# A change to a kernel

A Trainium2 kernel in raw Bass. Each change is traced through the code before it is run; then its result is given, and at the end why.

## The inputs

From the reference program:

~~~python
kernel_name = 'mk_prb_d1_jaxref_r4_11364c'
_drawn_inputs = setup_inputs
def setup_inputs(seed: int=0):
    np.random.seed(seed)
    _w = jnp.asarray
    def _L0_attn_setup():
        import jax, jax.numpy as jnp
        import numpy as np
        DIM = 256
        HEADS = 16
        HEAD_DIM = DIM // HEADS
        B, S = (4, 1024)
        key = jax.random.key(seed)
        ks = jax.random.split(key, 8)
        sc = 1.0 / np.sqrt(DIM)
        return {'x': jax.random.normal(ks[0], (B, S, DIM), dtype=jnp.float32), 'Wq': jax.random.normal(ks[1], (DIM, DIM), dtype=jnp.float32) * sc, 'Wk': jax.random.normal(ks[2], (DIM, DIM), dtype=jnp.float32) * sc, 'Wv': jax.random.normal(ks[3], (DIM, DIM), dtype=jnp.float32) * sc, 'Wp': jax.random.normal(ks[4], (DIM, DIM), dtype=jnp.float32) * sc, 'bp': jnp.zeros((DIM,), dtype=jnp.float32), 'conv_w': jax.random.normal(ks[5], (DIM, 3), dtype=jnp.float32) * (1.0 / np.sqrt(3.0)), 'conv_b': jnp.zeros((DIM,), dtype=jnp.float32)}
    _L0_attn_in = _L0_attn_setup()
    def _L0_ffn_setup():
        import jax, jax.numpy as jnp
        import numpy as np
        DIM = 256
        HIDDEN = 768
        SCALE = 1.0 / 127.0
        def _dequant(w_int, dtype):
            return w_int.astype(dtype) * jnp.asarray(SCALE, dtype)
        key = jax.random.key(seed)
        k_x, k_g, k_u, k_d = jax.random.split(key, 4)
        x = jax.random.normal(k_x, (4, 512, DIM), dtype=jnp.float32)
        w_gate = jax.random.randint(k_g, (HIDDEN, DIM), -127, 128, dtype=jnp.int32)
        w_up = jax.random.randint(k_u, (HIDDEN, DIM), -127, 128, dtype=jnp.int32)
        w_down = jax.random.randint(k_d, (DIM, HIDDEN), -127, 128, dtype=jnp.int32)
        return {'x': x, 'w_gate': w_gate, 'w_up': w_up, 'w_down': w_down}
    _L0_ffn_in = _L0_ffn_setup()
    _d = {'L0_attn_x': _L0_attn_in['x'], 'L0_attn_Wq': _L0_attn_in['Wq'], 'L0_attn_Wk': _L0_attn_in['Wk'], 'L0_attn_Wv': _L0_attn_in['Wv'], 'L0_attn_Wp': _L0_attn_in['Wp'], 'L0_attn_bp': _L0_attn_in['bp'], 'L0_attn_conv_w': _L0_attn_in['conv_w'], 'L0_attn_conv_b': _L0_attn_in['conv_b'], 'L0_ffn_w_gate': _L0_ffn_in['w_gate'], 'L0_ffn_w_up': _L0_ffn_in['w_up'], 'L0_ffn_w_down': _L0_ffn_in['w_down']}
    _x0 = _d['L0_attn_x']
    _d['L0_attn_x'] = jax.random.normal(jax.random.fold_in(jax.random.key(seed), 1), (8, 1024, 256), dtype=_x0.dtype)
    del _x0
    return _d
def setup_inputs(seed=0):
    import zlib
    import numpy as np
    out = dict(_drawn_inputs(seed))
    spreads = {'L0_attn_bp': (0.0, 2.0), 'L0_attn_conv_b': (0.0, 2.0)}
    factors = {'L0_attn_Wq': 64.0,
     'L0_attn_Wk': 64.0,
     'L0_attn_Wv': 64.0,
     'L0_attn_Wp': 8.0,
     'L0_attn_conv_w': 8.0}
    for name, (base, spread) in spreads.items():
        noise = np.random.default_rng([zlib.crc32(name.encode()), seed]).standard_normal(out[name].shape)
        drawn = base * np.exp(spread * noise) if base else spread * noise
        out[name] = jnp.asarray(drawn.astype(out[name].dtype))
    for name, factor in factors.items():
        out[name] = (out[name] * factor).astype(out[name].dtype)
    return out
~~~

## The kernel

This version passes the check below. Parts that the changes do not touch are left out, as marked.

~~~python
from contextlib import ExitStack
import concourse.bass as bass
from concourse import mybir
ALU = mybir.AluOpType
ACT = mybir.ActivationFunctionType
AX = mybir.AxisListType
F32 = mybir.dt.float32
F16 = mybir.dt.float16
I32 = mybir.dt.int32
P = 128
CHUNK = 512
TILES = CHUNK // P
PAIR = 2 * P
BANK = 512
HEADS = 16
EPS = 1e-5
FFN_SCALE = 1.0 / 127.0
EXPONENT = 0x7F800000
EXACT_INT = 2048.0
# ... lines 20 to 26 stand in the diff
    NB, S, D = x.shape
    HID = wgT.shape[1]
    KT = D // P
    J = HID // P
    HPB = HEADS // KT
    HD = D // HEADS
    CB = S // CHUNK
    AW = P + HPB
    VW = P + 1
    assert CB == 2 and KT == 2 and TILES == 4 and KT * D == BANK and KT * PAIR == BANK
    x_v = x.rearrange("b (c i p) d -> (b c) p i d", c=CB, p=P)
    out_v = out.rearrange("b (c i p) d -> (b c) p i d", c=CB, p=P)
    def at(b, c, per_step, k):
        return b * (CB * per_step) + (c * per_step + k)
    with ExitStack() as ctx:
        def sb(name, shape, dt=F32):
            return ctx.enter_context(nc.sbuf_tensor(name, shape, dt))
        def sem(name):
            return ctx.enter_context(nc.semaphore(name))
# ... lines 46 to 48 left out
        kv_w = [sb(f"kv_w{h}", [P, KT, 2 * D], F16) for h in "hl"]
        q_w = [sb(f"q_w{h}", [P, KT, D], F16) for h in "hl"]
# ... lines 51 to 59 left out
        ident = sb("ident", [P, P])
# ... lines 61 to 77 left out
        x_in = sb("x_in", [P, CB, TILES, D])
        bn_raw = sb("bn_raw", [P, CB, TILES, 6])
        ln_tmp = sb("ln_tmp", [P, 5, TILES])
        neg_mean = sb("neg_mean", [P, CB, TILES])
        var_eps = sb("var_eps", [P, CB, TILES])
        rstd = sb("rstd", [P, CB, TILES])
# ... lines 84 to 91 stand in the diff
        k_sb = sb("k_sb", [P, TILES, D])
        v_sb = sb("v_sb", [P, TILES, KT, VW])
        q_neg = sb("q_neg", [P, KT, CHUNK])
        q_exp = sb("q_exp", [P, KT, CHUNK])
        q_relu = sb("q_relu", [P, KT, CHUNK])
        q_sb = sb("q_sb", [P, CB, KT, CHUNK])
        state = sb("state", [P, KT, AW])
        den = sb("den", [P, TILES, KT, HPB])
        rden = sb("rden", [P, TILES, KT, HPB])
        attn = sb("attn", [P, TILES, D])
        local = sb("local", [P, KT, S])
        tap_part = sb("tap_part", [P, KT, CHUNK])
        y = sb("y", [P, KT, CHUNK])
        yh = sb("yh", [P, KT, CHUNK], F16)
        yl = sb("yl", [P, KT, CHUNK], F16)
        act_g = sb("act_g", [P, 2, CHUNK])
        hid = sb("hid", [P, 2, CHUNK])
        hh = sb("hh", [P, J, CHUNK], F16)
        hl = sb("hl", [P, J, CHUNK], F16)
        res = sb("res", [P, CB, TILES, D])
        out_sb = sb("out_sb", [P, CB, TILES, D])
        ps = ctx.enter_context(nc.psum_tensor("ps", [P, 8, BANK], F32))
        def gate_bank(j):
            return 2 * ((j + 1) % 2)
        RING = [4, 5, 7]
        STATE = 6
# ... lines 118 to 125 stand in the diff
        LAST_DOWN = [4, 5]
        def halves(bank):
            return ps[:, bank, :].rearrange("p (k n) -> p k n", k=2)
        w_in = {n: sem(f"w{n}_loaded") for n in ["q", "k", "v", "p", "g", "u", "d"]}
        small_in = sem("small_loaded")
        consts = sem("consts_made")
        ones_made = sem("ones_made")
        maxed = [sem(f"group{g}_maxed") for g in range(len(GROUPS))]
        reduced = [sem(f"group{g}_reduced") for g in range(len(GROUPS))]
        scaled = [sem(f"group{g}_scaled") for g in range(len(GROUPS))]
        small_op = sem("scale_steps")
        k_hi, v_hi, kv_lo, q_hi, q_lo = sem("k_hi"), sem("v_hi"), sem("kv_lo"), sem("q_hi"), sem("q_lo")
        p_hi, p_lo, d_hi, d_lo = sem("p_hi"), sem("p_lo"), sem("d_hi"), sem("d_lo")
        gate_up_hi, gate_up_lo = sem("gate_up_hi"), sem("gate_up_lo")
        gate_up_seen, down_seen = sem("gate_up_wide_seen"), sem("down_wide_seen")
        taps_made = sem("taps_made")
        x_loaded = [sem(f"x_loaded{c}") for c in range(CB)]
        out_stored = [sem(f"out_stored{c}") for c in range(CB)]
# ... lines 144 to 150 stand in the diff
        k_flipped, q_flipped, q_read = sem("k_flipped"), sem("q_flipped"), sem("q_read")
        qkv_done, den_kept, den_inv, attn_ready = sem("qkv_done"), sem("den_kept"), sem("den_inv"), sem("attn_ready")
        yT_done, y_ready, yh_ready, yl_ready = sem("yT_done"), sem("y_ready"), sem("yh_ready"), sem("yl_ready")
        wp_done, out_ready = sem("wp_done"), sem("out_ready")
        gu_done, silu_ready, hid_ready = sem("gu_done"), sem("silu_ready"), sem("hid_ready")
        hh_ready, hl_ready, down_done, res_ready = sem("hh_ready"), sem("hl_ready"), sem("down_done"), sem("res_ready")
        tap_scaled = sem("tap_scaled")
        mid_tap, left_tap, conv_done = sem("mid_tap"), sem("left_tap"), sem("conv_done")
# ... lines 159 to 168 left out
        def _(sp):
            def load_weights(n, w, raw):
                sp.dma_start(raw, w.rearrange("(k p) n -> p k n", p=P)).then_inc(w_in[n], 16)
            def ffn_rows(n, w):
                return ffn_raw[n][:, :].rearrange("p (k n) -> p k n", n=w.shape[1])
            sp.dma_start(x_in[:, 0, :, :], x_v[0]).then_inc(x_loaded[0], 16)
# ... lines 175 to 177 left out
            sp.dma_start(bp_sb[:, :], bp.rearrange("(o n) -> o n", o=1).broadcast_to([P, D])).then_inc(small_in, 16)
            sp.dma_start(x_in[:, 1, :, :], x_v[1]).then_inc(x_loaded[1], 16)
            load_weights("d", wdT, ffn_rows("d", wdT))
            load_weights("p", wpT, w_raw["p"][:, :, :])
            sp.dma_start(cw_raw[:, :, :], conv_w.rearrange("(k p) t -> p k t", p=P)).then_inc(small_in, 16)
            sp.dma_start(cb_raw[:, :], conv_b.rearrange("(k p) -> p k", p=P),
                         allow_slow_non_contiguous=True).then_inc(small_in, 16)
# ... lines 185 to 198 stand in the diff
            for c in range(CB):
                sp.wait_ge(out_stored[c], 16 * NB)
        @block.gpsimd
        def _(pool):
            def add_bias(b, c):
                nc.gpsimd.tensor_tensor(xb[:, c, :, :], x_in[:, c, :, :],
                                        bp_sb[:, :].unsqueeze(1).broadcast_to([P, TILES, D]),
                                        ALU.add).then_inc(xb_ready, 1)
            def normalise(c, i):
                return nc.gpsimd.tensor_scalar(xn[:, i, :], x_in[:, c, i, :], neg_mean[:, c, i:i + 1],
                                               rstd[:, c, i:i + 1], ALU.add, ALU.mult)
            def layernorm(b, c):
# ... lines 211 to 222 stand in the diff
                                               bass.bass_isa.ReduceOp.max).then_inc(reduced[g], 1)
            nc.gpsimd.memset(half[:, :], -0.5).then_inc(consts, 1)
            nc.gpsimd.memset(ident[:, :], 0.0).then_inc(consts, 1)
            nc.gpsimd.memset(head_mask[:, :], 1.0).then_inc(consts, 1)
            nc.gpsimd.memset(v_sb[:, :, :, P:VW], 1.0).then_inc(ones_made, 1)
            nc.gpsimd.memset(xT[:, 0, :, 0:1], 0.0).then_inc(ones_made, 1)
            nc.gpsimd.memset(xT[:, 1, :, CHUNK + 1:CHUNK + 2], 0.0).then_inc(ones_made, 1)
            pool.wait_ge(consts, 3)
            nc.gpsimd.affine_select(out=ident[:, :], in_=ident[:, :], compare_op=ALU.not_equal, fill=1.0,
# ... lines 232 to 235 left out
            pool.wait_ge(consts, 5)
            nc.gpsimd.affine_select(out=hm, in_=hm, compare_op=ALU.is_ge, fill=0.0, base=HD - 1,
                                    pattern=[[HD, HPB], [0, HD]], channel_multiplier=-1).then_inc(consts, 1)
# ... lines 239 to 256 stand in the diff
            for side, done, before in ((0, left_tap, mid_tap), (2, conv_done, left_tap)):
                for k in range(KT):
                    pool.wait_ge(before, at(NB - 1, 1, KT, k + 1))
                    nc.gpsimd.tensor_scalar(tap_part[:, k, :], xT[:, 1, k, side:side + CHUNK],
                                            cw[:, k, side:side + 1], None, ALU.mult).then_inc(tap_scaled, 1)
                    pool.wait_ge(tap_scaled, side // 2 * KT + k + 1)
                    here = local[:, k, CHUNK:S]
# ... lines 264 to 280 stand in the diff
            def high(dst, src, name, done):
# ... lines 282 to 290 stand in the diff
                    if not (isinstance(b, int) and b == 0):
                        act.wait_ge(y_ready, at(b - 1, c, 2, 2))
                    elif c == 0:
                        act.wait_ge(taps_made, 2)
                nc.scalar.activation(local[:, k, c * CHUNK:(c + 1) * CHUNK], xT[:, c, k, 1:1 + CHUNK],
                                     ACT.Identity, scale=cw[:, k, 1:2], bias=cb[:, k:k + 1]).then_inc(mid_tap, 1)
            def y_high(b, c, p):
                cols = slice(p * PAIR, (p + 1) * PAIR)
                act.wait_ge(y_ready, at(b, c, 2, p + 1))
                nc.scalar.activation(yh[:, :, cols], y[:, :, cols], ACT.Copy).then_inc(yh_ready, 1)
            def step(b, c, attend, ahead):
                past = not (isinstance(b, int) and b == 0 and c == 0)
                def key_parts(p):
                    bank = 2 * p
                    act.wait_ge(kv_done, at(b, c, 2, p + 1))
                    if past:
# ... lines 307 to 315 left out
                    for i in range(2):
                        ins = nc.scalar.activation(v_sb[:, 2 * p + i, :, 0:P],
                                                   ps[:, bank + i, D:2 * D].rearrange("p (k n) -> p k n", k=KT),
                                                   ACT.Copy)
                    ins.then_inc(v_ready, 1)
# ... lines 321 to 323 left out
                def query_parts():
                    act.wait_ge(q_done, at(b, c, 1, 1))
                    if past:
                        act.wait_ge(q_ready, at(b, c - 1, 1, 1))
                    nc.scalar.activation(q_neg[:, :, :], ps[:, 0:2, :], ACT.Relu, scale=q_flip).then_inc(q_flipped, 1)
                    nc.scalar.activation(q_relu[:, :, :], ps[:, 0:2, :], ACT.Relu, scale=q_down).then_inc(q_read, 1)
                    act.wait_ge(q_flipped, at(b, c, 1, 1))
                    nc.scalar.activation(q_exp[:, :, :], q_neg[:, :, :], ACT.Exp, scale=-1.0).then_inc(q_parts, 1)
                def silu(j):
                    act.wait_ge(gu_done, at(b, c, J, j + 1))
                    if past or j >= 2:
                        act.wait_ge(hid_ready, at(b, c, J, j - 1))
                    nc.scalar.activation(act_g[:, j % 2, :], ps[:, gate_bank(j), :], ACT.Silu,
                                         scale=silu_in).then_inc(silu_ready, 1)
                def hidden_high(j):
                    act.wait_ge(hid_ready, at(b, c, J, j + 1))
                    if past and j == 0:
# ... lines 341 to 347 stand in the diff
                key_parts(1)
                query_parts()
                if attend:
# ... lines 351 to 353 left out
                for j in range(J):
                    silu(j)
                    if j == 5 and past and not attend:
                        high(p_w[0][:, :, :], w_raw["p"][:, :, :], "p", p_hi)
                    if j == D_HIGH and not past:
# ... lines 359 to 370 stand in the diff
                        y_high(b, ac, 0)
                        y_high(b, ac, 1)
            run(act, step)
        @block.vector
        def _(dve):
            def stats(b, c):
                dve.wait_ge(x_loaded[c], (b + 1) * 16)
                for i in range(TILES):
# ... lines 379 to 381 left out
                dve.wait_ge(bn_seen, at(b, c, TILES, TILES))
                nc.vector.tensor_tensor(apart, even[:, :, 1], odd[:, :, 1], ALU.subtract)
                nc.vector.tensor_tensor(spread, even[:, :, 2], odd[:, :, 2], ALU.add)
                nc.vector.tensor_tensor(total, even[:, :, 1], odd[:, :, 1], ALU.add).then_inc(bn_merged, 1)
# ... lines 386 to 390 left out
                nc.vector.scalar_tensor_tensor(out=var, in0=spread, scalar=1.0 / D, in1=square, op0=ALU.mult,
                                               op1=ALU.add).then_inc(bn_var, 1)
# ... lines 393 to 403 stand in the diff
                ins.then_inc(small_op, 1)
                dve.wait_ge(small_op, ops[0])
# ... lines 406 to 413 left out
            def maximum(n, src, dims):
                g = [n in names for names in GROUPS].index(True)
                nc.vector.tensor_reduce(col(maxima, n), src, dims, ALU.max,
# ... lines 417 to 423 left out
            def low(dst, src, name, hi, halved, n, done):
                dve.wait_ge(halved, n)
                nc.vector.scalar_tensor_tensor(out=dst, in0=src, scalar=col(scale_up, name), in1=hi, op0=ALU.mult,
                                               op1=ALU.subtract).then_inc(done, 1)
# ... lines 428 to 438 left out
            powers(0)
            feature_scales("k", k_flip, k_down).then_inc(scaled[0], 1)
# ... lines 441 to 449 stand in the diff
            low(q_w[1][:, :, :], w_raw["q"][:, :, :], "q", q_w[0][:, :, :], q_hi, 1, q_lo)
            def gate_up_scales():
# ... lines 452 to 497 left out
            def normalise(b, c, p, banks):
                tiles = (2 * p, 2 * p + 1)
                src = {i: ps[:, banks[i], 0:KT * AW].rearrange("p (k n) -> p k n", k=KT) for i in tiles}
                for i in tiles:
                    dve.wait_ge(qkv_done, at(b, c, TILES, i + 1))
                    nc.vector.tensor_scalar(den[:, i, :, :], src[i][:, :, P:AW], 1e-6, None,
                                            ALU.max).then_inc(den_kept, 1)
                for i in tiles:
                    dve.wait_ge(den_kept, at(b, c, TILES, i + 1))
                    nc.vector.reciprocal(rden[:, i, :, :], den[:, i, :, :]).then_inc(den_inv, 1)
                for i in tiles:
                    dve.wait_ge(den_inv, at(b, c, TILES, i + 1))
                    nc.vector.tensor_tensor(attn[:, i, :].rearrange("p (k h e) -> p k h e", k=KT, h=HPB),
                                            src[i][:, :, 0:P].rearrange("p k (h e) -> p k h e", h=HPB),
                                            rden[:, i, :, :].unsqueeze(3).broadcast_to([P, KT, HPB, HD]),
                                            ALU.mult).then_inc(attn_ready, 1)
            def put_y(b, c, p, banks):
                cols = slice(p * PAIR, (p + 1) * PAIR)
                dve.wait_ge(yT_done, at(b, c, 2, p + 1))
                if p == 0:
                    dve.wait_ge(conv_done, at(b, c, KT, KT))
# ... lines 519 to 521 left out
                nc.vector.scalar_tensor_tensor(out=y[:, :, cols], in0=halves(banks[p]), scalar=attn_to_y,
                                               in1=local[:, :, c * CHUNK + p * PAIR:c * CHUNK + (p + 1) * PAIR],
                                               op0=ALU.mult, op1=ALU.add).then_inc(y_ready, 1)
            def y_low(b, c, p):
                cols = slice(p * PAIR, (p + 1) * PAIR)
                dve.wait_ge(yh_ready, at(b, c, 2, p + 1))
                nc.vector.tensor_tensor(yl[:, :, cols], y[:, :, cols], yh[:, :, cols],
                                        ALU.subtract).then_inc(yl_ready, 1)
            def output(b, c, p, banks):
                dve.wait_ge(wp_done, at(b, c, 2, p + 1))
                dve.wait_ge(res_ready, at(b, c, 2, p + 1))
                if not (isinstance(b, int) and b == 0):
                    dve.wait_ge(out_stored[c], b * 16)
                nc.vector.scalar_tensor_tensor(out=out_sb[:, c, 2 * p:2 * p + 2, :], in0=halves(banks[p]),
                                               scalar=y_down, in1=res[:, c, 2 * p:2 * p + 2, :],
                                               op0=ALU.mult, op1=ALU.add).then_inc(out_ready, 1)
            def tap(b, c, k, side):
# ... lines 539 to 541 left out
                nc.vector.scalar_tensor_tensor(out=here, in0=xT[:, c, k, side:side + CHUNK],
                                               scalar=cw[:, k, side:side + 1], in1=here,
                                               op0=ALU.mult, op1=ALU.add).then_inc(done, 1)
            def step(b, c, attend, ahead):
                past = not (isinstance(b, int) and b == 0 and c == 0)
                nb, ncx = (b, 1) if c == 0 else (b + 1, 0)
                if past:
                    pb, pc = (b, 0) if c == 1 else (b - 1, 1)
                def put_k(p):
# ... lines 551 to 553 left out
                    nc.vector.tensor_tensor(k_sb[:, 2 * p:2 * p + 2, :], k_exp[:, p, :, :], k_relu[:, p, :, :],
                                            ALU.add).then_inc(k_ready, 1)
                def put_q():
                    dve.wait_ge(q_parts, at(b, c, 1, 1))
                    nc.vector.tensor_tensor(q_sb[:, c, :, :], q_exp[:, :, :], q_relu[:, :, :],
                                            ALU.add).then_inc(q_ready, 1)
                def put_state():
                    dve.wait_ge(acc_done, at(b, c, 2, 2))
                    acc = halves(STATE)
                    for k in range(KT):
                        nc.vector.tensor_tensor(state[:, k, 0:P], acc[:, k, 0:P], head_mask[:, :], ALU.mult)
                        ins = nc.vector.tensor_scalar(state[:, k, P:AW], head_mask[:, 0:P:HD],
                                                      acc[:, k, P:P + 1], None, ALU.mult)
                    ins.then_inc(state_ready, 1)
                def hidden(j):
                    dve.wait_ge(silu_ready, at(b, c, J, j + 1))
                    if past or j >= 2:
                        dve.wait_ge(hl_ready, at(b, c, J, j - 1))
                    nc.vector.scalar_tensor_tensor(out=hid[:, j % 2, :], in0=act_g[:, j % 2, :], scalar=h_mul,
                                                   in1=ps[:, gate_bank(j) + 1, :], op0=ALU.mult,
                                                   op1=ALU.mult).then_inc(hid_ready, 1)
                def hidden_low(j):
                    dve.wait_ge(hh_ready, at(b, c, J, j + 1))
                    nc.vector.tensor_tensor(hl[:, j, :], hid[:, j % 2, :], hh[:, j, :],
                                            ALU.subtract).then_inc(hl_ready, 1)
# ... lines 579 to 584 stand in the diff
                if past and not attend:
                    weight_maximum("p")
                if past:
                    tap(pb, pc, 0, 0)
                    tap(pb, pc, 1, 0)
                if attend:
                    if ahead:
                        stats(nb, ncx)
                    normalise(b - 1, c, 0, QKV)
                put_k(0)
                if not past:
                    gate_up_scales()
                    gate_up_high("g", g_w)
                if past:
                    tap(pb, pc, 0, 2)
                if attend:
                    normalise(b - 1, c, 1, QKV)
                if past:
                    tap(pb, pc, 1, 2)
                put_k(1)
                if not past:
                    gate_up_high("u", u_w)
                    stats(nb, ncx)
                if attend:
# ... lines 609 to 612 left out
                elif past:
                    stats(nb, ncx)
                put_q()
                if not past:
                    gate_up_low_halves()
# ... lines 618 to 625 stand in the diff
                            put_state()
                        if j == 1 and not past:
                            late_maxima()
                        if j == 2 and not past:
# ... lines 630 to 645 stand in the diff
                    hidden(0)
                    hidden(1)
                    hidden_low(0)
# ... lines 649 to 651 left out
                    output(b - 1, c, 0, WP)
                    hidden(3)
                    hidden_low(2)
                    output(b - 1, c, 1, WP)
                    normalise(b, 0, 0, LAST_QKV[0])
                    hidden(4)
                    normalise(b, 0, 1, LAST_QKV[0])
# ... lines 659 to 671 left out
                    output(b, 0, 0, LAST_WP[0])
                    output(b, 0, 1, LAST_WP[0])
# ... lines 674 to 676 left out
                    output(b, 1, 0, LAST_WP[1])
                    output(b, 1, 1, LAST_WP[1])
# ... lines 679 to 683 left out
                step(b, 0, True, True)
                step(b, 1, True, True)
            step(NB - 1, 0, True, True)
# ... lines 687 to 711 stand in the diff
                    for k in range(KT):
                        ins = nc.tensor.matmul(dst, stat(s, k), mov(m, k), start=(n == 0 and k == 0),
                                               stop=(n == len(TERMS) - 1 and k == KT - 1))
# ... lines 715 to 723 stand in the diff
                    pe.wait_ge(state_ready, b + 1)
                    pe.wait_ge(q_ready, at(b, c, 1, 1))
                for k in range(KT):
                    ins = nc.tensor.matmul(ps[:, banks[i], k * AW:(k + 1) * AW], q_sb[:, c, k, i * P:(i + 1) * P],
                                           state[:, k, :], start=True, stop=True)
                ins.then_inc(qkv_done, 1)
            def transpose_attn(b, c, p, banks):
                pe.wait_ge(attn_ready, at(b, c, TILES, 2 * p + 2))
                for i in range(2):
                    for k in range(KT):
                        ins = nc.tensor.transpose(ps[:, banks[p], k * PAIR + i * P:k * PAIR + (i + 1) * P],
                                                  attn[:, 2 * p + i, k * P:(k + 1) * P], ident[:, :])
                ins.then_inc(yT_done, 1)
            def project_y(b, c, p, banks):
                pe.wait_ge(yl_ready, at(b, c, 2, p + 1))
                for i in range(2):
                    t = slice((2 * p + i) * P, (2 * p + i + 1) * P)
                    ins = three(ps[:, banks[p], i * D:(i + 1) * D], lambda s, k: (yh, yl)[s][:, k, t],
                                lambda m, k: p_w[m][:, k, :])
                ins.then_inc(wp_done, 1)
            def step(b, c, attend, ahead):
                zero = isinstance(b, int) and b == 0
# ... lines 746 to 752 stand in the diff
                    if past and p == 0:
                        pe.wait_ge(hid_ready, at(b, c - 1, J, J))
                    elif past:
# ... lines 756 to 768 stand in the diff
                def accumulate(p):
                    pe.wait_ge(k_ready, at(b, c, 2, p + 1))
                    pe.wait_ge(v_ready, at(b, c, 2, p + 1))
                    if c == 0 and p == 0 and not zero:
                        pe.wait_ge(state_ready, b)
                    for i in (2 * p, 2 * p + 1):
                        for k in range(KT):
                            ins = nc.tensor.matmul(ps[:, STATE, k * D:k * D + VW], k_sb[:, i, k * P:(k + 1) * P],
                                                   v_sb[:, i, k, :], start=(c == 0 and i == 0 and k == 0),
                                                   stop=(c == CB - 1 and i == TILES - 1), skip_group_check=True)
                    ins.then_inc(acc_done, 1)
                def project_q():
                    pe.wait_ge(v_ready, at(b, c, 2, 1))
                    if zero and c == 0:
# ... lines 783 to 790 stand in the diff
                        pe.wait_ge(v_ready, at(b, c, 2, 2))
                    elif j == 1:
                        pe.wait_ge(q_read, at(b, c, 1, 1))
# ... lines 794 to 813 stand in the diff
                        for i in range(2):
                            t = slice((2 * p + i) * P, (2 * p + i + 1) * P)
                            ins = nc.tensor.matmul(ps[:, banks[p], i * D:(i + 1) * D], h[:, j, t], w[:, j, :],
                                                   start=start and i == 0, stop=stop, skip_group_check=True)
                        return ins
                    for j in range(J):
                        if p == 0:
                            pe.wait_ge(hh_ready, at(b, c, J, j + 1))
                        both(hh, d_w[0], j, start=(j == 0))
                    with pe.If(is_wide["down"]):
                        pe.wait_ge(d_lo, 1)
                        for j in range(J):
                            both(hh, d_w[1], j)
                    for j in range(J):
                        if p == 0:
                            pe.wait_ge(hl_ready, at(b, c, J, j + 1))
                        ins = both(hl, d_w[0], j, stop=(j == J - 1))
# ... lines 831 to 839 stand in the diff
                    pe.wait_ge(res_ready, at(b, c - 1, 2, 2))
                    query(b - 1, c, 2, QKV)
                    pe.wait_ge(attn_ready, at(b - 1, c, TILES, 1))
                    query(b - 1, c, 3, QKV)
                project_q()
                if attend:
# ... lines 846 to 849 left out
                if not past:
# ... lines 851 to 855 left out
                if attend:
                    if isinstance(b, int) and b == 1 and c == 0:
                        pe.wait_ge(p_hi, 1)
                        pe.wait_ge(p_lo, 1)
                    project_y(b - 1, c, 0, WP)
                if ahead:
                    for j in range(2, J):
# ... lines 863 to 877 stand in the diff
                    gate_up(2)
                    project_y(b - 1, c, 1, WP)
                    gate_up(3)
                    pe.wait_ge(y_ready, at(b - 1, c, 2, 2))
                    query(b, first, 0, LAST_QKV[0])
                    query(b, first, 1, LAST_QKV[0])
                    gate_up(4)
                    pe.wait_ge(out_ready, at(b - 1, c, 2, 1))
                    query(b, first, 2, LAST_QKV[0])
                    pe.wait_ge(out_ready, at(b - 1, c, 2, 2))
                    query(b, first, 3, LAST_QKV[0])
                    gate_up(5)
                    transpose_attn(b, first, 0, LAST_YT[0])
                    transpose_attn(b, first, 1, LAST_YT[0])
                    pe.wait_ge(hid_ready, at(b, c, J, 5))
# ... lines 893 to 895 left out
                    pe.wait_ge(hid_ready, at(b, c, J, J))
# ... lines 897 to 927 left out
~~~

## The check

Each version is built for the chip and then run in the instruction-level simulator with its race detector on. The run must end, and the outputs must be finite and agree with the reference within bounds. A version can fail by a data race, a semaphore race, a deadlock, NaN or inf, wrong values, a read of memory that it has not written, or a refusal by the build. The simulator fills memory that was never written with NaN and refuses most reads of bytes that still belong to an earlier tile.

## Change 1, to the kernel above

~~~diff
--- before.py
+++ after.py
@@ -20,7 +20,8 @@
 X_UP = 2.0 ** 10
 W_UP = 2.0 ** 14
 H_DOWN = 2.0 ** -20
-WARM_UP = 22
+WARM_UP = 40
+X_HIGH, X_LOW = 2, 2
 D_HIGH = 4
 TINY = 2.0 ** -96
 def build(nc, x, wqT, wkT, wvT, wpT, bp, conv_w, conv_b, wgT, wuT, wdT, out):
@@ -84,8 +85,10 @@
         xn = sb("xn", [P, TILES, D])
         xb = sb("xb", [P, CB, TILES, D])
         xT = sb("xT", [P, CB, KT, CHUNK + 2])
-        xh = sb("xh", [P, CB, KT, CHUNK], F16)
-        xl = sb("xl", [P, CB, KT, CHUNK], F16)
+        xn_h = sb("xn_h", [P, TILES, D], F16)
+        xn_l = sb("xn_l", [P, TILES, D], F16)
+        xh = sb("xh", [P, CB, TILES, KT, P], F16)
+        xl = sb("xl", [P, CB, TILES, KT, P], F16)
         k_neg = sb("k_neg", [P, 2, 2, D])
         k_exp = sb("k_exp", [P, 2, 2, D])
         k_relu = sb("k_relu", [P, 2, 2, D])
@@ -118,8 +121,7 @@
         QKV = [RING[i % 3] for i in range(4)]
         YT = [RING[4 % 3], RING[5 % 3]]
         WP = [RING[6 % 3], RING[7 % 3]]
-        XT = [RING[8 % 3], RING[9 % 3]]
-        DOWN = [gate_bank(J - 2), XT[0]]
+        DOWN = [gate_bank(J - 2), QKV[2]]
         LAST_QKV = [[7, STATE, 4, 5], [2, 3, 0, 1]]
         LAST_YT = [[7, STATE], [2, 0]]
         LAST_WP = [[7, STATE], [3, 1]]
@@ -144,7 +146,9 @@
         bn_seen, bn_merged, ln_ready = sem("bn_seen"), sem("bn_merged"), sem("ln_ready")
         bn_squared, bn_var = sem("bn_squared"), sem("bn_var")
         rstd_ready, xn_ready, xb_ready = sem("rstd_ready"), sem("xn_ready"), sem("xb_ready")
-        xT_done, xT_ready, xl_ready = sem("xT_done"), sem("xT_ready"), sem("xl_ready")
+        xn_h_ready, xn_l_ready = sem("xn_h_ready"), sem("xn_l_ready")
+        turns_due = sem("turns_due")
+        xh_turned, xl_turned, xT_ready = sem("xh_turned"), sem("xl_turned"), sem("xT_ready")
         kv_done, k_parts, v_ready, k_ready = sem("kv_done"), sem("k_parts"), sem("v_ready"), sem("k_ready")
         acc_done, state_ready = sem("acc_done"), sem("state_ready")
         q_done, q_parts, q_ready = sem("q_done"), sem("q_parts"), sem("q_ready")
@@ -185,14 +189,24 @@
             def store(b, c):
                 sp.wait_ge(out_ready, at(b, c, 2, 2))
                 sp.dma_start(out_v[b * CB + c], out_sb[:, c, :, :]).then_inc(out_stored[c], 16)
+            def turn(b, c):
+                for half_, out_, ready, turned in ((xn_h, xh, xn_h_ready, xh_turned),
+                                                   (xn_l, xl, xn_l_ready, xl_turned)):
+                    sp.wait_ge(ready, at(b, c, 1, 1))
+                    sp.sem_inc(turns_due, 1)
+                    sp.dma_start_transpose(out_[:, c, :, :, :].rearrange("p i k t -> p (i k) t"),
+                                           half_[:, :, :].rearrange("p i d -> p (i d)")).then_inc(turned, 16)
+            turn(0, 0)
             def step(b, c, attend, ahead):
-                if attend:
-                    store(b - 1, c)
                 if not (isinstance(b, int) and b == NB - 1):
                     if isinstance(b, int) and b == 0 and c == 0:
                         sp.wait_ge(xb_ready, 1)
-                    sp.wait_ge(xn_ready, at(b, c, 2, 2))
+                    sp.wait_ge(xn_ready, at(b, c, 1, 1))
                     sp.dma_start(x_in[:, c, :, :], x_v[CB * b + (c + CB)]).then_inc(x_loaded[c], 16)
+                if ahead:
+                    turn(*((b, 1) if c == 0 else (b + 1, 0)))
+                if attend:
+                    store(b - 1, c)
             run(sp, step)
             for c in range(CB):
                 store(NB - 1, c)
@@ -211,12 +225,23 @@
                 pool.wait_ge(ln_ready, at(b, c, 1, 1))
                 nc.gpsimd.tensor_tensor(rstd[:, c, :], var_eps[:, c, :], half[:, :], ALU.pow).then_inc(rstd_ready, 1)
                 pool.wait_ge(rstd_ready, at(b, c, 1, 1))
-                pool.wait_ge(xT_done, at(b, c - 1, 2, 2))
+                pool.wait_ge(xn_l_ready, at(b, c, 1, 0))
                 add_bias(b, c)
                 for i in range(TILES):
                     ins = normalise(c, i)
-                    if i % 2 == 1:
-                        ins.then_inc(xn_ready, 1)
+                ins.then_inc(xn_ready, 1)
+            def put_xT(b, c):
+                pool.wait_ge(xh_turned, at(b, c, 16, 16))
+                pool.wait_ge(xl_turned, at(b, c, 16, 16))
+                if not (isinstance(b, int) and b == 0):
+                    pool.wait_ge(conv_done, at(b, c, KT, -KT))
+                if c == 1:
+                    nc.gpsimd.tensor_tensor(xT[:, 0, :, CHUNK + 1:CHUNK + 2], xh[:, 1, 0, :, 0:1],
+                                            xl[:, 1, 0, :, 0:1], ALU.add)
+                    nc.gpsimd.tensor_tensor(xT[:, 1, :, 0:1], xh[:, 0, TILES - 1, :, P - 1:P],
+                                            xl[:, 0, TILES - 1, :, P - 1:P], ALU.add)
+                nc.gpsimd.tensor_tensor(xT[:, c, :, 1:1 + CHUNK].rearrange("p k (i t) -> p i k t", i=TILES),
+                                        xh[:, c, :, :, :], xl[:, c, :, :, :], ALU.add).then_inc(xT_ready, 1)
             def across(g):
                 pool.wait_ge(maxed[g], len(GROUPS[g]))
                 nc.gpsimd.partition_all_reduce(group(over_all, g), group(maxima, g), P,
@@ -239,18 +264,22 @@
             pool.wait_ge(ln_ready, 1)
             nc.gpsimd.tensor_tensor(rstd[:, 0, :], var_eps[:, 0, :], half[:, :], ALU.pow).then_inc(rstd_ready, 1)
             pool.wait_ge(rstd_ready, 1)
-            for i in range(TILES):
-                ins = normalise(0, i)
-                if i % 2 == 1:
-                    ins.then_inc(xn_ready, 1)
-                    across(i // 2)
+            normalise(0, 0)
+            normalise(0, 1)
+            across(0)
+            normalise(0, 2)
+            normalise(0, 3).then_inc(xn_ready, 1)
+            across(1)
+            put_xT(0, 0)
             across(2)
             pool.wait_ge(small_in, 48)
             add_bias(0, 0)
             across(3)
             def step(b, c, attend, ahead):
                 if ahead:
-                    layernorm(*((b, 1) if c == 0 else (b + 1, 0)))
+                    nb, ncx = (b, 1) if c == 0 else (b + 1, 0)
+                    layernorm(nb, ncx)
+                    put_xT(nb, ncx)
                 if isinstance(b, int) and b == 0 and c == 0:
                     across(4)
             run(pool, step)
@@ -264,17 +293,11 @@
                     nc.gpsimd.tensor_tensor(here, here, tap_part[:, k, :], ALU.add).then_inc(done, 1)
         @block.scalar
         def _(act):
-            def transposed(b, c, p):
-                act.wait_ge(xT_done, at(b, c, 2, p + 1))
-                src = halves(XT[p])
-                if p == 0 and not (isinstance(b, int) and b == 0):
-                    act.wait_ge(conv_done, at(b, c, KT, -KT))
-                nc.scalar.activation(xT[:, c, :, 1 + p * PAIR:1 + (p + 1) * PAIR], src, ACT.Copy)
-                if c == 1 and p == 0:
-                    nc.scalar.activation(xT[:, 0, :, CHUNK + 1:CHUNK + 2], src[:, :, 0:1], ACT.Copy)
-                    act.wait_ge(xT_ready, at(b, 0, 2, 2))
-                    nc.scalar.activation(xT[:, 1, :, 0:1], xT[:, 0, :, CHUNK:CHUNK + 1], ACT.Copy)
-                nc.scalar.activation(xh[:, c, :, p * PAIR:(p + 1) * PAIR], src, ACT.Copy).then_inc(xT_ready, 1)
+            def x_high(b, c):
+                act.wait_ge(xn_ready, at(b, c, 1, 1))
+                if not (isinstance(b, int) and b == 0 and c == 0):
+                    act.wait_ge(xh_turned, at(b, c, 16, 0))
+                nc.scalar.activation(xn_h[:, :, :], xn[:, :, :], ACT.Copy).then_inc(xn_h_ready, 1)
             for n, w in (("k", wkT), ("v", wvT)):
                 act.dma_start(w_raw[n][:, :, :], w.rearrange("(k p) n -> p k n", p=P)).then_inc(w_in[n], 16)
             nc.scalar.preload_act_table(ACT.Exp)
@@ -282,9 +305,8 @@
                 g = [name in names for names in GROUPS].index(True)
                 act.wait_ge(scaled[g], 1)
                 nc.scalar.activation(dst, src, ACT.Copy, scale=col(scale_up, name)).then_inc(done, 1)
-            transposed(0, 0, 0)
+            x_high(0, 0)
             high(kv_w[0][:, :, 0:D], w_raw["k"][:, :, :], "k", k_hi)
-            transposed(0, 0, 1)
             high(q_w[0][:, :, :], w_raw["q"][:, :, :], "q", q_hi)
             def middle_tap(b, c, k):
                 if k == 0:
@@ -341,7 +363,7 @@
                         act.wait_ge(down_done, at(b, c - 1, 2, 2))
                     nc.scalar.activation(hh[:, j, :], hid[:, j % 2, :], ACT.Copy).then_inc(hh_ready, 1)
                 if past:
-                    act.wait_ge(xT_ready, at(b, c, 2, 1))
+                    act.wait_ge(xT_ready, at(b, c, 1, 1))
                     for k in range(KT):
                         middle_tap(*((b, 0) if c == 1 else (b - 1, 1)), k)
                 key_parts(0)
@@ -359,12 +381,12 @@
                         high(d_w[0][:, :, :], ffn_raw["d"][:, :].rearrange("p (k n) -> p k n", k=J), "d", d_hi)
                     if j >= 1:
                         hidden_high(j - 1)
+                    if j == X_HIGH and ahead:
+                        x_high(*((b, 1) if c == 0 else (b + 1, 0)))
                     if not ahead and j in (1, 2):
                         middle_tap(b, c, j - 1)
                 hidden_high(J - 1)
                 if ahead:
-                    for p in range(2):
-                        transposed(*((b, 1) if c == 0 else (b + 1, 0)), p)
                     nc.scalar.preload_act_table(ACT.Exp)
                 else:
                     for ac in range(CB):
@@ -393,11 +415,11 @@
                 dve.wait_ge(bn_var, at(b, c, 1, 1))
                 nc.vector.tensor_scalar(var_eps[:, c, :], var, EPS, X_UP ** -2,
                                         ALU.add, ALU.mult).then_inc(ln_ready, 1)
-            def x_low(b, c, p):
-                cols = slice(p * PAIR, (p + 1) * PAIR)
-                dve.wait_ge(xT_ready, at(b, c, 2, p + 1))
-                nc.vector.tensor_tensor(xl[:, c, :, cols], xT[:, c, :, 1 + p * PAIR:1 + (p + 1) * PAIR],
-                                        xh[:, c, :, cols], ALU.subtract).then_inc(xl_ready, 1)
+            def x_low(b, c):
+                dve.wait_ge(xn_h_ready, at(b, c, 1, 1))
+                if not (isinstance(b, int) and b == 0 and c == 0):
+                    dve.wait_ge(xl_turned, at(b, c, 16, 0))
+                nc.vector.tensor_tensor(xn_l[:, :, :], xn[:, :, :], xn_h[:, :, :], ALU.subtract).then_inc(xn_l_ready, 1)
             ops = [0]
             def scale_op(ins):
                 ops[0] += 1
@@ -441,9 +463,8 @@
             nc.vector.tensor_scalar(kv_w[0][:, :, D:2 * D], w_raw["v"][:, :, :], col(scale_up, "v"), None,
                                     ALU.mult).then_inc(v_hi, 1)
             low(kv_w[1][:, :, D:2 * D], w_raw["v"][:, :, :], "v", kv_w[0][:, :, D:2 * D], v_hi, 1, kv_lo)
-            x_low(0, 0, 0)
+            x_low(0, 0)
             low(kv_w[1][:, :, 0:D], w_raw["k"][:, :, :], "k", kv_w[0][:, :, 0:D], k_hi, 1, kv_lo)
-            x_low(0, 0, 1)
             powers(1)
             feature_scales("q", q_flip, q_down).then_inc(scaled[1], 1)
             weight_maximum("u")
@@ -579,6 +600,8 @@
                 def put_res(p, banks):
                     dve.wait_ge(down_done, at(b, c, 2, p + 1))
                     dve.wait_ge(xb_ready, at(b, c, 1, 1))
+                    if attend:
+                        dve.wait_ge(out_ready, at(b - 1, c, 2, p + 1))
                     nc.vector.scalar_tensor_tensor(out=res[:, c, 2 * p:2 * p + 2, :], in0=halves(banks[p]),
                                                    scalar=f_down, in1=xb[:, c, 2 * p:2 * p + 2, :],
                                                    op0=ALU.mult, op1=ALU.add).then_inc(res_ready, 1)
@@ -618,8 +641,6 @@
                 if ahead:
                     for j in range(J):
                         hidden(j)
-                        if j == J - 1 and attend:
-                            output(b - 1, c, 1, WP)
                         if j >= 1:
                             hidden_low(j - 1)
                         if j == 1 and c == CB - 1:
@@ -630,16 +651,18 @@
                             down_scales()
                         if j == 3 and past and not attend:
                             projection_scales()
+                        if j == X_LOW:
+                            x_low(nb, ncx)
                         if j == 3 and attend:
                             output(b - 1, c, 0, WP)
                     hidden_low(J - 1)
+                    if attend:
+                        output(b - 1, c, 1, WP)
                     if past and not attend:
                         low(p_w[1][:, :, :], w_raw["p"][:, :, :], "p", p_w[0][:, :, :], p_hi, 1, p_lo)
                     if not past:
                         down_low_half()
                         attention_scales()
-                    x_low(nb, ncx, 0)
-                    x_low(nb, ncx, 1)
                     put_res(0, DOWN)
                     put_res(1, DOWN)
                 else:
@@ -687,25 +710,8 @@
             step(NB - 1, 1, True, False)
         @block.tensor
         def _(pe):
-            def transpose_x(b, c, attend, first):
-                for p in range(2):
-                    pe.wait_ge(xn_ready, at(b, c, 2, p + 1))
-                    if not first:
-                        if p == 0:
-                            if attend:
-                                pe.wait_ge(y_ready, at(b - 1, c - 1, 2, 2))
-                            elif not (isinstance(b, int) and b == 0 and c == 1):
-                                pe.wait_ge(res_ready, at(b, c - 2, 2, 2))
-                        else:
-                            if attend:
-                                pe.wait_ge(out_ready, at(b - 1, c - 1, 2, 1))
-                            else:
-                                pe.wait_ge(xT_ready, at(b, c - 1, 2, 2))
-                    for i in range(2):
-                        for k in range(KT):
-                            ins = nc.tensor.transpose(ps[:, XT[p], k * PAIR + i * P:k * PAIR + (i + 1) * P],
-                                                      xn[:, 2 * p + i, k * P:(k + 1) * P], ident[:, :])
-                    ins.then_inc(xT_done, 1)
+            def tiles_of(bank):
+                return ps[:, bank, :].rearrange("p (i t) -> p i t", i=TILES)
             TERMS = [(0, 0), (1, 0), (0, 1)]
             def three(dst, stat, mov):
                 for n, (s, m) in enumerate(TERMS):
@@ -715,9 +721,6 @@
                 return ins
             pe.wait_ge(consts, 6)
             for _ in range(WARM_UP):
-                nc.tensor.matmul(ps[:, 3, 0:P], ident[:, :], ident[:, :], start=True, stop=True)
-            transpose_x(0, 0, False, True)
-            for _ in range(4):
                 nc.tensor.matmul(ps[:, 3, 0:P], ident[:, :], ident[:, :], start=True, stop=True)
             def query(b, c, i, banks):
                 if i == 0:
@@ -746,7 +749,7 @@
                 past = not (zero and c == 0)
                 x2 = [xh, xl]
                 def project_kv(p):
-                    pe.wait_ge(xT_ready, at(b, c, 2, p + 1))
+                    pe.wait_ge(xh_turned, at(b, c, 16, 16))
                     if not past:
                         pe.wait_ge(k_hi, 1)
                         pe.wait_ge(v_hi, 1)
@@ -756,13 +759,12 @@
                         pe.wait_ge(res_ready, at(b, c - 1, 2, 1))
                     for n, (s, m) in enumerate(TERMS):
                         if n == 1:
-                            pe.wait_ge(xl_ready, at(b, c, 2, p + 1))
+                            pe.wait_ge(xl_turned, at(b, c, 16, 16))
                         elif n == 2 and not past:
                             pe.wait_ge(kv_lo, 2)
                         for i in range(2):
-                            t = slice((2 * p + i) * P, (2 * p + i + 1) * P)
                             for k in range(KT):
-                                ins = nc.tensor.matmul(ps[:, 2 * p + i, :], x2[s][:, c, k, t], kv_w[m][:, k, :],
+                                ins = nc.tensor.matmul(ps[:, 2 * p + i, :], x2[s][:, c, 2 * p + i, k, :], kv_w[m][:, k, :],
                                                        start=(n == 0 and k == 0),
                                                        stop=(n == len(TERMS) - 1 and k == KT - 1))
                     ins.then_inc(kv_done, 1)
@@ -783,8 +785,8 @@
                         pe.wait_ge(q_hi, 1)
                         pe.wait_ge(q_lo, 1)
                     for m in range(KT):
-                        ins = three(ps[:, m, :], lambda s, k: q_w[s][:, k, m * P:(m + 1) * P],
-                                    lambda s, k: x2[s][:, c, k, :])
+                        ins = three(tiles_of(m), lambda s, k: q_w[s][:, k, m * P:(m + 1) * P],
+                                    lambda s, k: x2[s][:, c, :, k, :])
                     ins.then_inc(q_done, 1)
                 def gate_up(j):
                     if j == 0:
@@ -794,20 +796,20 @@
                     else:
                         pe.wait_ge(hid_ready, at(b, c, J, j - 1))
                     for n, w in enumerate((g_w, u_w)):
-                        dst = ps[:, gate_bank(j) + n, :]
+                        dst = tiles_of(gate_bank(j) + n)
                         cols = slice(j * P, (j + 1) * P)
                         for k in range(KT):
-                            nc.tensor.matmul(dst, w[0][:, k, cols], xh[:, c, k, :], start=(k == 0), stop=False)
+                            nc.tensor.matmul(dst, w[0][:, k, cols], xh[:, c, :, k, :], start=(k == 0), stop=False)
                     with pe.If(is_wide["gate_up"]):
                         pe.wait_ge(gate_up_lo, 2)
                         for n, w in enumerate((g_w, u_w)):
                             for k in range(KT):
-                                nc.tensor.matmul(ps[:, gate_bank(j) + n, :], w[1][:, k, j * P:(j + 1) * P],
-                                                 xh[:, c, k, :], start=False, stop=False)
+                                nc.tensor.matmul(tiles_of(gate_bank(j) + n), w[1][:, k, j * P:(j + 1) * P],
+                                                 xh[:, c, :, k, :], start=False, stop=False)
                     for n, w in enumerate((g_w, u_w)):
                         for k in range(KT):
-                            ins = nc.tensor.matmul(ps[:, gate_bank(j) + n, :], w[0][:, k, j * P:(j + 1) * P],
-                                                   xl[:, c, k, :], start=False, stop=(k == KT - 1))
+                            ins = nc.tensor.matmul(tiles_of(gate_bank(j) + n), w[0][:, k, j * P:(j + 1) * P],
+                                                   xl[:, c, :, k, :], start=False, stop=(k == KT - 1))
                     ins.then_inc(gu_done, 1)
                 def down(p, banks):
                     def both(h, w, j, start=False, stop=False):
@@ -831,9 +833,8 @@
                     ins.then_inc(down_done, 1)
                 project_kv(0)
                 if attend:
-                    pe.wait_ge(xT_ready, at(b, c, 2, 2))
+                    pe.wait_ge(res_ready, at(b, c - 1, 2, 1))
                     query(b - 1, c, 0, QKV)
-                    pe.wait_ge(res_ready, at(b, c - 1, 2, 1))
                     query(b - 1, c, 1, QKV)
                 project_kv(1)
                 if attend:
@@ -863,15 +864,14 @@
                         gate_up(j)
                     if attend:
                         project_y(b - 1, c, 1, WP)
-                    nb, ncx = (b, 1) if c == 0 else (b + 1, 0)
-                    transpose_x(nb, ncx, attend, False)
                     pe.wait_ge(hid_ready, at(b, c, J, J - 1))
                     if not past:
                         pe.wait_ge(d_hi, 1)
                         pe.wait_ge(down_seen, 1)
                         is_wide["down"] = pe.value_load(wide[0:1, 2:3].bitcast(I32))
                     down(0, DOWN)
-                    pe.wait_ge(xT_ready, at(nb, ncx, 2, 1))
+                    if past and not attend:
+                        pe.wait_ge(res_ready, at(b, c - 1, 2, 2))
                     down(1, DOWN)
                 else:
                     first, second = 0, 1
~~~

### Trace

1. Diff in order.
 - WARM_UP goes to 40; X_HIGH and X_LOW are both 2.
 - New fp16 `xn_h`, `xn_l`; `xh`, `xl` become [P, CB, TILES, KT, P].
 - XT goes; DOWN becomes [gate_bank(4), QKV[2]].
 - Semaphores `xn_h_ready`, `xn_l_ready`, `turns_due`, `xh_turned`, `xl_turned` appear; `xT_done`, `xl_ready` go.
 - SP gains `turn`, and `store` moves after it.
 - Pool: the layernorm wait changes, `xn_ready` counts one per chunk, and `put_xT` is new.
 - ACT: `transposed` becomes `x_high`. DVE: `x_low` is whole-chunk, output 1 moves, `put_res` gains a wait.
 - PE: `transpose_x` and its waits go; operands are re-indexed and the waits before query and down change.

2. Layout. The source `half_` is [128 tokens, 1024], column i*256 + k*128 + p. The destination viewed as "p (i k) t" has 8 blocks of 128, block a = 2i+k. Block 5 is columns 640..767, so i=2, k=1: channel 128+p of tile 2. PE reads `x2[s][:, c, 2 * p + i, k, :]`, the same place. The moving operand `xh[:, c, :, k, :]` is 4 by 128 = 512 columns in token order, and `tiles_of` gives the bank in that order. The indices agree.

3. Legality. The transpose is fp16, issued from SP, into SBUF, with 128 partitions. The Trainium skill's DMA page asks for HWDGE, 2-byte data, an SBUF destination and a partition count that is a multiple of 16. Its warning about concurrent streams concerns transposes from different queues; both here are on SP. Pool reads and writes only SBUF in `put_xT`, with three free dims. `turns_due` has no waiter, so no wait can be met wrongly. Growth is 4 KiB per partition; the whole total cannot be formed from the printed declarations.

4. Can two transposes share a count of `xh_turned`? Number chunks n = 2b+c. `x_high(n)` waits 16n, so turn n-1 has fully landed before `xn_h_ready` reaches n+1 and SP issues turn n. `x_low(n)` waits `xl_turned` 16n likewise. At n=1 both are 16, at n=15 both are 240. Partial fills cannot mix.

5. Are `xn`, `xn_h` and `xn_l` overwritten early? Pool normalise(n) waits `xn_l_ready` at n, so `x_low(n-1)` is complete, and it had waited for `xn_h_ready` n. Both readers of `xn` are done. `x_high(n)` follows `xn_ready` n+1, hence DVE's read of the old `xn_h` is finished as well. The chain closes through Pool.

6. Is `xh[:, c]` overwritten while PE reads it? Turn n+1 replaces chunk n-1. `x_high(n+1)` stands after silu(2) of step n, which waited `gu_done` 6n+3. PE matmuls complete in order, so every matmul of step n-1 is done. Pool's `put_xT(n)` may read the other slot's last tile; layernorm(n+1) follows it on Pool, and its `xn_ready` gates `x_high(n+1)`. The low half is issued later still.

7. `xT` reuse. `put_xT(n)` waits `conv_done` 2n-2, so chunks up to n-2 are finished. For n=3 the count is 4, which covers chunk 1, last user of xT[:, 1], and chunk 0. For n=1 there is no wait and no former reader. Column 513 of slot 0 comes from xh[:, 1, 0, :, 0]; column 0 of slot 1 from xh[:, 0, 3, :, 127]. The outer zero columns are memset on Pool and never overwritten. ACT waits `xT_ready` n+1 in step n before the middle tap of chunk n-1, so the halo from chunk n is present.

8. Is `xb` exposed by losing `xT_done`? add_bias(n+2) waits `xn_l_ready` n+2, reached at j=2 of DVE step n, before `put_res` of step n reads the same slot. That alone leaves a gap. However, layernorm(n+2) first waits `ln_ready` n+3, produced by stats(n+2) in DVE step n+1, behind put_res(n) on the FIFO DVE queue. The gap is covered. `x_in` reload waits `xn_ready` n+1; add_bias precedes the normalises except in chunk 0, where `xb_ready` 1 is waited.

9. Banks. RING gives QKV = [4,5,7,4], YT = [5,7], WP = [4,5], DOWN = [2,7], the same numbers as before.
 - query 0 and 1 reuse banks 4 and 5, last read by outputs 0 and 1 of the previous step. PE waits `res_ready` of put_res(0). Both outputs precede put_res(0) on DVE. The explicit `out_ready` wait there covers only output 0, but in-order DVE completion covers output 1.
 - down(1) uses bank 7: with attend, project_y(1) waited `yl_ready`, after put_y(1) read it. In step (0,1) the new `res_ready` 2 wait closes it. In step (0,0) nothing used bank 7.
 - down(0) on bank 2 follows `hid_ready` 5. query 2 still waits `res_ready` of part 2.

10. `res` reuse: put_res(p) overwrites what output(b-1, c, p) reads; the added `out_ready` wait orders each half. In the last step both outputs of chunk b-1 are issued earlier, so the count is available.

11. Startup cycle? Pool issues across(1), then put_xT(0,0) waits for turn 0. That needs x_low(0,0), which follows powers(0) and needs reduced[0], already issued. powers(1) needs only across(1), ahead of put_xT. Later maxima follow x_low on DVE, and across(2) and across(3) follow put_xT. late_maxima at j=1 and down_scales at j=2 precede x_low(0,1); Pool then runs layernorm(0,1). ACT reaches x_high at j=2 after hidden_high(1), needing only hidden(1). across(4) stands after put_xT(0,1), which needs nothing beyond that x_low. No cycle is seen; bodies of the maxima helpers are left out.

12. Steady cycle? In step n: stats(n+1), Pool layernorm, x_high at j=2, x_low at j=2, turn, put_xT. Turn waits precede store, and output comes after x_low on DVE, so SP is free for it. output's `out_stored` wait needs a store issued two steps earlier. put_xT(n+1) needs conv of chunk n-1, whose mid tap needs only xT_ready n+1 from the previous Pool step. PE's down waits on neither turn. It advances.

13. Values. `xT` becomes high plus low, about 22 bits instead of fp32, the precision the projections already had. The 2^10 scale keeps normal LN values in fp16 range.

14. Forecast: the version should pass. The riskiest access is turn n+1 writing `xh` over a slot PE reads, closed by silu's `gu_done` wait ahead of `x_high`. The remaining doubt is builder treatment of the SBUF-to-SBUF transpose and the left-out waits.

Verdict before the run: it passes the check (chance of passing: 79 in 100).

### Result

The version passed the check.

## Why change 1 passed

A near version failed with a data race:

~~~text
RaceCondition: Single-core race (core 0)
WRITE(res) without proper synchronization with prior op READ(res) which is DVE instruction #185, but this WRITE is only synchronized with DVE instructions through #184.
[cut]
~~~

From that version to this one:

~~~diff
--- before.py
+++ after.py
@@ -601,4 +601,6 @@
                     dve.wait_ge(down_done, at(b, c, 2, p + 1))
                     dve.wait_ge(xb_ready, at(b, c, 1, 1))
+                    if attend:
+                        dve.wait_ge(out_ready, at(b - 1, c, 2, p + 1))
                     nc.vector.scalar_tensor_tensor(out=res[:, c, 2 * p:2 * p + 2, :], in0=halves(banks[p]),
                                                    scalar=f_down, in1=xb[:, c, 2 * p:2 * p + 2, :],
~~~

The riskiest place is `res[:, c, 2:4, :]`. `output(b - 1, c, 1, WP)` reads it as `in1`, and `put_res(1, DOWN)` overwrites it.

In the kernel before the change, output 1 stood before `hidden_low(4)` and `hidden_low(5)`. `down` waits `hl_ready` up to `J` = 6, and `put_res` waits `down_done`, so that chain also covered output 1.

The change puts output 1 after `hidden_low(J - 1)`. The chain then ends one DVE instruction short. This matches the message: the WRITE is "only synchronized with DVE instructions through #184", likely `hidden_low(5)`, and the READ is #185, likely output 1. The message does not name the instructions, and part 1 as the failing pair is also likely.

`dve.wait_ge(out_ready, at(b - 1, c, 2, p + 1))` adds the missing edge: part 1 waits for output 1 itself. Output 0, at j = 3, is still covered by the later `hl_ready` increments.

The deciding rule comes from the message: program order on DVE does not clear a read followed by an overlapping write; a semaphore chain that reaches the reader, or an explicit drain, is needed. The Trainium skill calls VectorE's queue strict FIFO and measures a hazard for read-after-write, so it does not show that this write-after-read harms a chip (not run).

The trace in hindsight. The forecast was right. Step 10 decided it: it pairs the write in `put_res` with the read in `output` and closes it by the added `out_ready` wait for each half. It does not say that moving output 1 behind `hidden_low(J - 1)` is what removed the old cover through `hl_ready` and `down_done`.

One detail is false: step 12 says that the mid tap of chunk n-1 needs only `xT_ready`, but `middle_tap` also waits `y_ready` (from b = 1 on) or `taps_made`. The `y_ready` wait is for the chunk two before the tapped one, so it does not change the forecast. Step 11 rested on left-out helper bodies, and step 10's remark on the last step on left-out lines. The pass settles, for the build and the simulator only, step 14's doubts about the SBUF-to-SBUF transpose and the left-out waits.

To carry over. When an instruction moves later on its own queue, recount which increments a later overlapping write's cross-engine wait still covers: a chain through an increment issued before the moved reader no longer orders that reader.
